# A change to a kernel

A Trainium2 kernel in raw Bass. Each change is traced through the code before it is run; then its result is given, and at the end why.

## The inputs

From the reference program:

~~~python
kernel_name = 'mk_macaron_d2_jaxref_r8_6f1f97'
~~~

The reference program's inputs, by name, type and shape:

~~~text
L0_attn_x: float32 [2, 512, 256]
L0_attn_w_qkv: float32 [256, 768]
L0_attn_w_out: float32 [256, 256]
L0_attn_ln_scale: float32 [16]
L0_attn_ln_bias: float32 [16]
L0_ffn_weight: float32 [256, 256]
L0_ffn_lora_A: float32 [8, 16, 256]
L0_ffn_lora_B: float32 [8, 256, 16]
L0_ffn_router_w: float32 [8, 256]
L1_attn_Wq: float32 [256, 256]
L1_attn_Wk: float32 [256, 256]
L1_attn_Wv: float32 [256, 256]
L1_attn_Wo: float32 [256, 256]
L1_attn_lambda_q1: float32 [8]
L1_attn_lambda_k1: float32 [8]
L1_attn_lambda_q2: float32 [8]
L1_attn_lambda_k2: float32 [8]
L1_attn_subln_weight: float32 [16]
L1_ffn_gate_w: float32 [32, 256]
L1_ffn_w1: float32 [32, 256, 176]
L1_ffn_w2: float32 [32, 176, 256]
L1_ffn_w3: float32 [32, 256, 176]
L1_ffn_sw1: float32 [256, 352]
L1_ffn_sw2: float32 [352, 256]
L1_ffn_sw3: float32 [256, 352]
~~~

## The kernel

This version passes the check below. Parts that the changes do not touch are left out, as marked.

~~~python
from contextlib import ExitStack
import concourse.bass as bass
from concourse import mybir
F32 = mybir.dt.float32
BF16 = mybir.dt.bfloat16
U32 = mybir.dt.uint32
ALU = mybir.AluOpType
ACT = mybir.ActivationFunctionType
AX_X = mybir.AxisListType.X
P = 128
B, N, D = 2, 512, 256
T = B * N // P
TB = N // P
C = D // P
# ... lines 15 to 19 left out
HD = 16
MU = 4
# ... lines 22 to 25 left out
NE, TOPK, CAP, INTER = 32, 6, 256, 176
IH = INTER // 2
IC = 64
IA = INTER - IC
EPAD = NE + 2
SI = 2 * INTER
ROW = D + 1 + NE
SLOTS = NE * CAP
NB = 4
# ... lines 35 to 42 left out
def macaron_kernel(nc, d, out):
    ctx = ExitStack()
    with ctx:
# ... lines 46 to 49 left out
        parts = [nc.dram_tensor(f"parts{n}", [2, B, D // w, KPARTS, w, N], BF16, kind="Internal").ap()
                 for n, w in enumerate((HD, HD // 2))]
# ... lines 52 to 55 left out
        XT = sb("XT", [P, C, B * N])
        V = sb("V", [P, T, D])
        W13 = sb("W13", [P, NE * C * 2 * INTER])
        WF = sb("WF", [P, C, FW - LE + LW])
        LB = sb("LB", [P, D])
        WA = sb("WA", [P, C, 4 * D])
        SW13 = V[:, :, :].rearrange("p t d -> p (t d)")[:, 0:C * 2 * SI].rearrange("p (c n) -> p c n", c=C)
        SW2 = sb("SW2", [P, 3, D])
        GW = sb("GW", [P, C, NE])
        stack_mem = sb("stack_mem", [P, 8192])
        e_mem = sb("e_mem", [P, 4096])
# ... lines 67 to 94 left out
        lgt = sb("lgt", [P, 2, P])
        s4 = sb("s4", [P, 4])
        hs1 = sb("hs1", [P, 2, 32])
        hs2 = sb("hs2", [P, 2, 32])
        hs3 = sb("hs3", [P, 2, 32])
        hs4 = sb("hs4", [P, 2, 32])
        rec = sb("rec", [P, 2, TB, MU])
        amap = sb("amap", [P, TB, MU, HD])
        nm = sb("nm", [P, 2, TB, MU])
        nmr = sb("nmr", [P, TB, MU])
        one = sb("one", [P, 1])
        turn = sb("turn", [P, 1])
        mp = sb("mp", [P, TB, 3, MU], BF16)
        mr = sb("mr", [3 * MU, N], BF16)
        m8 = sb("m8", [P, T])
        rs8 = sb("rs8", [P, T])
        pe_ = sb("pe", [P, T, EPAD])
        rep8 = sb("rep8", [P, T, 8])
        mkb = sb("mkb", [P, T, NE], BF16)
        s8 = sb("s8", [P, T, 8])
        s8z = sb("s8z", [P, T, 8])
        idx = sb("idx", [P, T, 8], U32)
        meta_w = sb("meta_w", [P, NB, 2])
        meta_i = sb("meta_i", [P, NB, 2], U32)
        PS = ctx.enter_context(nc.psum_tensor("PS", [P, 8, 512], F32))
        KS = [stack_mem[:, 2048 * r:2048 * r + 1024].bitcast(BF16).rearrange("p (m t) -> p m t", m=MU) for r in range(4)]
        QS = [stack_mem[:, 2048 * r + 1024:2048 * r + 2048].bitcast(BF16).rearrange("p (m t) -> p m t", m=MU) for r in range(4)]
        E = [e_mem[:, 2048 * r:2048 * r + 2048].rearrange("p (m t) -> p m t", m=MU) for r in range(2)]
# ... lines 123 to 130 stand in the diff
            x, h = r % 2, r // 2 % 2
            return slice(2 * x + h, 2 * x + h + 1)
        FULL = [e_mem[:, 3072 + 512 * r:3584 + 512 * r] for r in range(2)]
        EJ = [mem.rearrange("p (m t) -> p m t", m=MU) for mem in
              (stack_mem[:, 0:2048], stack_mem[:, 2048:4096], e_mem[:, 0:2048], e_mem[:, 2048:4096])]
        RT1 = [e_mem[:, 512 * r:512 * r + 512] for r in range(2)]
        RT2 = [e_mem[:, 1024 + 512 * r:1536 + 512 * r] for r in range(2)]
        ZS = [e_mem[:, 512 * g:512 * g + 512] for g in range(2)]
        ZF = [e_mem[:, 1024 + 512 * g:1536 + 512 * g] for g in range(2)]
        at = [0]
        def take(mem, n):
            at[0] += n
            return mem[:, at[0] - n:at[0]]
        ROUTE = (NE - NB) * C * 2 * INTER
        at[0] = ROUTE
        SRC = take(W13, T * ROW).rearrange("p (t r) -> p t r", t=T)
        rpe = take(W13, TB * EPAD).rearrange("p (t e) -> p t e", t=TB)
        mk = take(W13, TB * NE).rearrange("p (t e) -> p t e", t=TB)
        wt = take(W13, TB * NE).rearrange("p (t e) -> p t e", t=TB)
        at[0] = 0
        XB = [take(stack_mem, 2 * ROW).rearrange("p (s r) -> p s r", s=2) for _ in range(NB)]
        W2E = [take(stack_mem, 512).rearrange("p (i n) -> p i n", i=2) for _ in range(NB)]
        XBT = [take(stack_mem, 512).rearrange("p (c s) -> p c s", c=C) for _ in range(2)]
        OB = [take(stack_mem, 512).rearrange("p (s n) -> p s n", s=2) for _ in range(NB)]
        at[0] = 0
        HSH = [take(e_mem, SI) for _ in range(2)]
        GSH = [take(e_mem, SI) for _ in range(2)]
# ... lines 158 to 164 stand in the diff
        WFF = WF[:, :, :].rearrange("p c n -> p (c n)")
        rms = take(WFF, 4 * P).rearrange("p (k h) -> p k h", k=4)
        HSQ = [take(WFF, P).rearrange("p (t d) -> p t d", t=TB) for _ in range(2)]
        AHEAD = 28
        UNITS = 16
        SIDE_ROW = dict(xt0=200, xt1=204, out0=212, out1=216, ln0=236, ln1=240, route=256)
        def row_bank(z):
            return 3 + (z + sum(at_row <= z for at_row in SIDE_ROW.values())) % 3
        def side_bank(name):
            z = SIDE_ROW[name]
            return 3 + (z + sum(at_row < z for at_row in SIDE_ROW.values())) % 3
        FLOG = [PS[:, 2 * h + 1, P:2 * P].rearrange("p (t e) -> p t e", t=TB) for h in range(2)]
        LOG = [[PS[:, bank, P:2 * P].rearrange("p (t e) -> p t e", t=TB) for bank in banks] for banks in ((4, 6), (side_bank("route"), 6))]
        POS = [[PS[:, bank, o:o + TB * NE].rearrange("p (t e) -> p t e", t=TB) for bank, o in where]
               for where in (((5, 0), (7, 0)), ((side_bank("route"), 2 * P), (7, 0)))]
        LOGITS = ((4, 6), (side_bank("route"), 6))
        MT = PS[0:3 * MU, 7, 0:N // 2].bitcast(BF16)
        STORED = 16 * (3 + KPARTS)
        STACK = 16 * 2 * len(RUNS)
        names = """ident_in x_in0 x_in1 x_in2 x_in3 ffw_in attn0_in attn1_in shared_in sw13_in w13_in const_in lam_in
        pool_const init_rows dve_self pool_self final_store
        ln_var0 ln_rstd0 xn_ready0 xt_psum0 xt_ready0 ln_var1 ln_rstd1 xn_ready1 xt_psum1 xt_ready1
        ff_pad ff_log ff_lcopy ff_lt ff_shift ff_exp ff_a ff_acopy ff_g ff_gt ff_z ff_out ff_done
        a0_proj a0_v a0_rope a0_sum a0_mean a0_center a0_square a0_var a0_rstd a0_norm a0_full
        sp_psum sp_high sp_rest sp_mid sp_parts sp_stored00 sp_stored01 sp_stored10 sp_stored11
        u0_scores u0_square u0_far u0_masked u0_e u0_av u0_os u0_ot u0_rec u0_rows u0_va
        att_ready0 att_ready1 wo_psum0 wo_psum1 res_done0 res_done1
        a1_v_psum a1_v stack_pad01 stack_pad23 lam_sum lam_exp rms_var rms_rstd u1_sq u1_sum w13_tail
# ... lines 193 to 198 left out
        e_h e_silu e_g e_out e_ob pool_turn y_added0 y_added1 y_sum""".split()
        S = {n: sem(n) for n in names}
        stk = [sem(f"stack_in{r}") for r in range(4)]
        block = ctx.enter_context(nc.Block())
        def bc(ap, shape, dim):
            return ap.unsqueeze(dim).broadcast_to(shape)
        LN_TURN = [0, 1, 3, 4, 5, 7]
        @block.sync
        def _(sp):
            for q in range(4):
                sp.dma_start(X[:, 2 * q:2 * q + 2, :], d["x"][2 * P * q:2 * P * (q + 1), :]
                             .rearrange("(t p) d -> p t d", p=P)).then_inc(S[f"x_in{q}"], 16)
            sp.dma_start(ident[:, :], d["ident"]).then_inc(S["ident_in"], 16)
            sp.dma_start(WF[:, :, 0:FW], d["wf"]).then_inc(S["ffw_in"], 16)
            sp.dma_start(LB[:, :], d["lb"]).then_inc(S["ffw_in"], 16)
            for dst, src in ((mask, "mask"), (trif, "trif"), (slot0, "slot0"), (tok, "tok")):
                sp.dma_start(dst[:, :], d[src]).then_inc(S["const_in"], 16)
            for dst, src in ((rope_c, "rope_c"), (rope_s, "rope_s"), (empty, "empty")):
                sp.dma_start(dst[:, :, :], d[src]).then_inc(S["const_in"], 16)
            sp.dma_start(WA[:, :, :], d["wa0"]).then_inc(S["attn0_in"], 16)
            for j, name in enumerate(("ln_scale", "ln_bias")):
                sp.dma_start(lnsb[:, j:j + 1], bc(d[name], [P // HD, HD], 0)).then_inc(S["attn0_in"], 16)
            sp.dma_start(SW2[:, :, :], d["sw2"]).then_inc(S["shared_in"], 16)
            sp.dma_start(GW[:, :, :], d["gw"]).then_inc(S["shared_in"], 16)
            for j, name in enumerate(("lq1", "lk1", "lq2", "lk2")):
                sp.dma_start(lamv[:, j, :], bc(d[name], [P, 8], 0)).then_inc(S["lam_in"], 16)
            sp.dma_start(subw[:, :], bc(d["subln"], [P // HD, HD], 0)).then_inc(S["lam_in"], 16)
            slots = xbuf.rearrange("(e s p) r -> p e s r", s=2, p=P)
            sp.wait_ge(S["const_in"], 16 * 7)
            for s in range(2):
                sp.dma_start(slots[:, :, s, :], bc(empty[:, s, :], [P, NE, ROW], 1)).then_inc(S["init_rows"], 16)
# ... lines 230 to 235 stand in the diff
                    for dst, x, c in ((QS, 0, cq), (KS, 1, ck)):
                        src = parts[n][x, b, bass.ds(g * MU, MU), c:c + count, :, :]
                        sp.dma_start(dst[slot][w * first:w * (first + count), :, :],
                                     src.rearrange("m c i t -> (c i) m t")).then_inc(stk[slot], 16)
            def store_part(n, b, h, c):
                w = parts[n].shape[4]
                maps = slice(h * (P // w), (h + 1) * (P // w))
                for x in range(2):
                    ready = T + 4 * b + 2 * h + x + 1 if n else TB * (b + 1)
                    sp.wait_ge(S[("sp_high", "sp_mid", "sp_parts")[c]], ready)
                    for slot in range(c, KPARTS if x else 3, 3):
                        sp.dma_start(parts[n][x, b, maps, slot, :, :], PT[b][c][:, 2 * x + h, :])\
                            .then_inc(S[f"sp_stored{b}{h}"], 16)
            def parts_stored(n, b, h):
                sp.wait_ge(S[f"sp_stored{b}{h}"], STORED * (n + 1))
            def experts(n):
                def load(e, k, first=False):
                    if not (first and n == 0):
                        sp.wait_ge(S["e_meta"], n * NE + e - NB + 1)
                        sp.wait_ge(S["e_xbt_psum"], n * NE + e - NB + 1)
                        sp.wait_ge(S["e_out"], n * NE + e - NB + 1)
                    sp.dma_start(XB[k], xbuf[bass.ds(e * CAP, CAP), :].rearrange("(s p) r -> p s r", p=P))\
                        .then_inc(S[f"e_xb{k}"], 16)
                    sp.dma_start(W2E[k][0:IH, 0, :], d["w2"][bass.ds(e * IH, IH), 0:D]).then_inc(S[f"e_w2{k}"], 16)
                    sp.dma_start(W2E[k][IH:IA, 0, :], d["w2"][bass.ds(e * IH, IA - IH), D:]).then_inc(S[f"e_w2{k}"], 16)
                    for s in range(2):
                        sp.dma_start(W2E[k][s * IC:(s + 1) * IC, 1, :], d["w2"][bass.ds(e * IH + (IA - IH), IC), D:])\
                            .then_inc(S[f"e_w2{k}"], 16)
                for r in range(2):
# ... lines 265 to 271 stand in the diff
            def store_tiles(n):
                for t in range(T):
                    sp.wait_ge(S["s_y"], n * T + t + 1)
                    sp.dma_start(y_dram[n][0][t * P:(t + 1) * P, :], X[:, t, :]).then_inc(S["y_stored"], 16)
            def load_sum(n):
                for k, dst in enumerate((X, XN)):
                    sp.wait_ge(S[f"y_added{k}"], 16 * NE * (n + 1))
                    for q in range(4):
                        sp.dma_start(dst[:, 2 * q:2 * q + 2, :], y_dram[n][k][2 * P * q:2 * P * (q + 1), :]
                                     .rearrange("(t p) d -> p t d", p=P)).then_inc(S[f"x_in{q}"], 16)
            def store_half(n, b, h):
                for c in range(3):
                    store_part(n, b, h, c)
            def load_unit0(u):
                b, g = u // 4, u % 4
                if g % 2 == 0:
                    parts_stored(0, b, g // 2)
                if u >= 2:
                    sp.wait_ge(S["u0_scores"], 8 * u - 8)
                load_stack(0, 2 + u % 2, g, b)
            store_half(0, 0, 0)
            load_unit0(0)
            load_unit0(1)
            store_half(0, 0, 1)
            store_half(0, 1, 0)
            load_unit0(2)
# ... lines 298 to 308 stand in the diff
            sp.dma_start(WA[:, :, :], d["wa1"]).then_inc(S["attn1_in"], 16)
            store_tiles(0)
            experts(0)
            load_sum(0)
            for s in range(2):
                sp.dma_start(slots[:, :, s, D:], bc(empty[:, s, D:], [P, NE, ROW - D], 1)).then_inc(S["init_rows"], 16)
            def max_rows(u, slot):
                sp.wait_ge(S["u1_mr"], u + 1)
                sp.dma_start(QS[slot][96:99, :, :], mr[:, :]).then_inc(S["u1_mrow"], 16)
            def load_unit(u):
                load_stack(1, u % 4, u % 8, u // 8)
            store_half(1, 0, 0)
            parts_stored(1, 0, 0)
            load_unit(0)
            store_half(1, 0, 1)
            load_unit(1)
            load_unit(2)
            max_rows(0, 0)
            store_half(1, 1, 0)
            load_unit(3)
            max_rows(1, 1)
            store_half(1, 1, 1)
            for b in range(B):
                for h in range(2):
                    if b + h:
                        parts_stored(1, b, h)
            for u in range(UNITS - 4):
                sp.wait_ge(S["u1_scores"], 16 * u + 16)
# ... lines 337 to 344 stand in the diff
            sp.dma_start(SW13, d["sw13"]).then_inc(S["sw13_in"], 16)
            store_tiles(1)
            experts(1)
            load_sum(1)
            rows = out.rearrange("b n d -> (b n) d")
            for q in range(4):
                sp.wait_ge(S["y_sum"], 4 + q + 1)
                sp.dma_start(rows[2 * P * q:2 * P * (q + 1), :].rearrange("(t p) d -> p t d", p=P), X[:, 2 * q:2 * q + 2, :])\
                    .then_inc(S["final_store"], 16)
            sp.wait_ge(S["final_store"], 64)
        @block.tensor
        def _(pe):
            mm = nc.tensor.matmul
            def transpose_pair(turn, b, i, ready, value, bank=None):
                pe.wait_ge(ready, value)
                q = 2 * b + i
                for c in range(C):
                    for h in range(2):
                        o = c * 256 + h * P
                        last = nc.tensor.transpose(PS[:, q if bank is None else bank, o:o + P],
                                                   XN[:, 2 * q + h, c * P:(c + 1) * P], ident[:, :])
                last.then_inc(S[f"xt_psum{b}"], 1)
            def ln_pair(n, b, i, bank=None):
                transpose_pair(LN_TURN[n], b, i, S[f"xn_ready{b}"], TB * n + 2 * i + 2, bank)
            def ln_transposes(n, b):
                for i in range(2):
                    ln_pair(n, b, i)
            def xt_wait(turn, b, i):
# ... lines 373 to 375 left out
            def tile_logits(bank, b, weights):
                for c in range(C):
                    for i in range(TB):
                        last = mm(PS[32 * i:32 * i + 32, bank, 0:P], weights[:, c, :], xt(c, TB * b + i),
                                  start=(c == 0), stop=(c == C - 1), skip_group_check=True)
# ... lines 381 to 387 left out
            def ff_lora(n, b):
                for c in range(C):
                    last = mm(PS[:, 2 * b, :], WF[:, c, D:D + LE * RANK], XT[:, c, b * N:(b + 1) * N],
                              start=(c == 0), stop=(c == C - 1))
# ... lines 392 to 398 left out
            def ff_base(b):
                for i in range(TB):
                    for c in range(C):
                        mm(PS[:, 4 + 2 * b + i // 2, (i % 2) * D:(i % 2 + 1) * D], xt(c, TB * b + i), WF[:, c, 0:D],
                           start=(i % 2 == 0 and c == 0), stop=False, skip_group_check=True)
            def ff_add(n, b):
                pe.wait_ge(S["ff_z"], 2 * n + b + 1)
                for i in range(TB):
                    last = mm(PS[:, 4 + 2 * b + i // 2, (i % 2) * D:(i % 2 + 1) * D], ZS[b][:, i * P:(i + 1) * P], LB[:, :],
                              start=False, stop=True, skip_group_check=True)
# ... lines 409 to 430 left out
            def out_tile(k, b, i, h, bank=None):
                xt_wait(2 + 4 * k, b, i)
                for c in range(C):
                    last = mm(PS[:, 4 + 2 * b + i if bank is None else bank, h * D:(h + 1) * D], xt(c, TB * b + 2 * i + h), WA[:, c, 3 * D:],
                              start=(c == 0), stop=(c == C - 1))
# ... lines 436 to 479 left out
            def attn0():
# ... lines 481 to 483 left out
                for s in range(T + 3):
# ... lines 485 to 487 left out
                    if s < T:
# ... lines 489 to 492 left out
                        for o, lo, hi in ((4, 0, 2 * D), (5, 2 * D, 3 * D)):
                            for c in range(C):
                                last = mm(PS[:, o + 2 * (s % 2), 0:hi - lo], xt(c, s), WA[:, c, lo:hi],
                                          start=(c == 0), stop=(c == C - 1))
# ... lines 497 to 506 left out
                def scores(u, j, hp):
# ... lines 508 to 517 left out
                    for k in range(2):
                        m = 2 * hp + k
                        last = mm(PS[:, bank + k, 0:N - j * P], KS[slot][:, m, j * P:(j + 1) * P],
                                  QS[slot][:, m, j * P:N], start=True, stop=True)
                    last.then_inc(S["u0_scores"], 1)
                def av(u, j):
# ... lines 524 to 529 left out
                    for m in range(MU):
                        last = mm(PS[32 * m:32 * m + 32, 6, j * P:N], VA[:, u % 2, j, m, :],
                                  EJ[j][:, m, 0:N - j * P], start=(j == 0), stop=(j == TB - 1),
                                  skip_group_check=True)
# ... lines 534 to 569 left out
            def positions(n, h):
                pe.wait_ge(S[f"g_mask{h}"], n + 1)
                for i in range(TB):
                    t = TB * h + i
                    for k in range(t + 1):
                        last = mm(POS[n][h][:, i, :], (ones if k < t else tri)[:, :], mkb[:, k, :],
                                  start=(k == 0), stop=(k == t))
                last.then_inc(S[f"g_pos{h}"], 1)
            def first_half(n, t):
                q = n * T + t
                for k in range(2):
                    if t >= 2:
                        pe.wait_ge(S["s_g"], q - 1)
                    for c in range(C):
                        last = mm(PS[:, 2 * k + t % 2, 0:SI], xt(c, t), SW13[:, c, k * SI:(k + 1) * SI],
                                  start=(c == 0), stop=(c == C - 1))
                last.then_inc(S["s_h"], 1)
            def shared(n):
                def second_half(t):
# ... lines 589 to 592 left out
                    for k in range(3):
                        w = min(P, SI - k * P)
                        last = nc.tensor.transpose(PS[0:w, 4, k * P:(k + 1) * P], GSH[t % 2][:, k * P:k * P + w], ident[:, :])
                    last.then_inc(S["s_gt_psum"], 1)
                    pe.wait_ge(S["s_gt"], q + 1)
                    if t >= 1:
                        pe.wait_ge(S["s_y"], q)
                    for k in range(3):
                        w = min(P, SI - k * P)
                        last = mm(PS[:, 5, 0:D], GTS[0:w, k, :], SW2[0:w, k, :], start=(k == 0), stop=(k == 2))
                    last.then_inc(S["s_out"], 1)
                if n == 0:
                    pe.wait_ge(S["sw13_in"], 16)
                    first_half(0, 0)
                    first_half(0, 1)
                    positions(0, 1)
                pe.wait_ge(S["g_weight0"], n + 1)
                for t in range(T):
                    second_half(t)
                    if t + 2 < T:
                        first_half(n, t + 2)
            def experts(n):
                def turn_x(e, k, h, fresh=False):
                    pe.wait_ge(S[f"e_xb{k}"], 16 * (NE // NB) * n + 16 * (h + 1))
                    if not fresh:
                        pe.wait_ge(S["e_xbt"], NE * n + e - 1)
                    for c in range(C):
                        for s in range(2):
                            last = nc.tensor.transpose(PS[:, k % 2, c * 256 + s * P:c * 256 + (s + 1) * P],
                                                       XB[k][:, s, c * P:(c + 1) * P], ident[:, :])
                    last.then_inc(S["e_xbt_psum"], 1)
# ... lines 624 to 646 stand in the diff
                    pe.wait_ge(S[f"e_w2{k}"], 64 * (NE // NB) * n + 64 * (h + 1))
                    if not fresh:
                        pe.wait_ge(S["e_ob"], NE * n + e)
                    for s in range(2):
                        mm(PS[:, 6 + s, 0:D], GEA[k % 2][0:IA, s * P:(s + 1) * P], W2E[k][0:IA, 0, :], start=True, stop=False)
                    for s in range(2):
                        rows = slice(s * IC, (s + 1) * IC)
                        last = mm(PS[:, 6 + s, 0:D], GEC[k % 2][rows, :], W2E[k][rows, 1, :], start=False, stop=True)
# ... lines 655 to 671 stand in the diff
                    for k in range(NB):
                        step(NB * h + k, k, h)
                for k in range(NB):
                    step(NE - NB + k, k, NE // NB - 1, last=True)
                down(NE - 1, NB - 1, NE // NB - 1, False)
            def attn1():
                ln_transposes(4, 0)
                pe.wait_ge(S["attn1_in"], 16)
                for r in range(8):
                    b, half, x = r // 4, r // 2 % 2, r % 2
                    if r == 4:
                        ln_transposes(4, 1)
                    xt_wait(LN_TURN[4], b, 1)
                    if r >= 2:
                        pe.wait_ge(S["sp_rest"], T + r - 1)
                    for c in range(C):
                        last = mm(PS[:, 6 + r % 2, :], WA[:, c, x * D + half * P:x * D + (half + 1) * P],
                                  XT[:, c, b * N:(b + 1) * N], start=(c == 0), stop=(c == C - 1))
                    last.then_inc(S["sp_psum"], 1)
                def project_v(t):
                    if t >= 2:
                        pe.wait_ge(S["a1_v"], t - 1)
                    for c in range(C):
                        last = mm(PS[:, t % 2, 0:D], xt(c, t), WA[:, c, 2 * D:3 * D], start=(c == 0), stop=(c == C - 1))
                    last.then_inc(S["a1_v_psum"], 1)
                def bank_free(bank, z, side=None):
                    for back in range(z - 1, max(z - 4, -1), -1):
                        for name, ready, value in (("xt0", "xt_ready0", 13), ("xt1", "xt_ready0", 14), ("out0", "res_done0", 3),
# ... lines 700 to 706 left out
                def row_scores(z):
# ... lines 708 to 712 left out
                    mm(PS[:, row_bank(z), :], QS[slot][0:96, x % MU, x // MU * P:(x // MU + 1) * P], KS[slot][0:96, x % MU, :],
# ... lines 714 to 722 left out
                def av(u, j):
                    pe.wait_ge(S["u1_exp"], 16 * u + 4 * j + 4)
                    for m in range(MU):
                        last = mm(PS[32 * m:32 * m + 32, 6, :], VA[:, u % 2, j, m // 2, :], E[j % 2][:, m, :],
                                  start=(j == 0), stop=(j == TB - 1), skip_group_check=True)
# ... lines 728 to 760 left out
                def unit(u):
                    pe.wait_ge(S["u1_mrow"], 16 * u + 16)
                    pe.wait_ge(S["u1_va"], u + 1)
                    for j in range(TB):
# ... lines 765 to 772 left out
                        for m in range(MU):
# ... lines 774 to 776 left out
                            mm(PS[:, y % 3, :], KS[u % 4][0:99, m, j * P:(j + 1) * P], QS[u % 4][0:99, m, :],
# ... lines 778 to 819 left out
        def _(dve):
# ... lines 821 to 826 left out
            def add_sums(n, q):
                dve.wait_ge(S[f"x_in{q}"], 16 * (3 + 2 * n))
                pair = slice(2 * q, 2 * q + 2)
                v.tensor_tensor(X[:, pair, :], X[:, pair, :], XN[:, pair, :], ALU.add).then_inc(S["y_sum"], 1)
            def moments(n, b):
                tiles = slice(TB * b, TB * b + TB)
# ... lines 833 to 1029 left out
            def shift(n, h):
                t4 = slice(TB * h, TB * h + TB)
# ... lines 1032 to 1034 left out
            def choose(n, h):
                t4 = slice(TB * h, TB * h + TB)
# ... lines 1037 to 1049 left out
            def place(n, h):
                t4 = slice(TB * h, TB * h + TB)
                dve.wait_ge(S[f"g_pos{h}"], n + 1)
                ch.link(v.scalar_tensor_tensor(mk[:, :, :], POS[n][h], float(CAP), mk[:, :, :], ALU.is_lt, ALU.mult))
# ... lines 1054 to 1066 left out
            def shared(n):
                def gate(t):
                    q = n * T + t
                    dve.wait_ge(S["s_silu"], q + 1)
                    if t >= 2:
                        dve.wait_ge(S["s_gt_psum"], q - 1)
                    v.tensor_tensor(GSH[t % 2], HSH[t % 2], PS[:, 2 + t % 2, 0:SI], ALU.mult).then_inc(S["s_g"], 1)
                def add(t):
                    dve.wait_ge(S["s_out"], n * T + t + 1)
                    v.scalar_tensor_tensor(X[:, t, :], PS[:, 5, 0:D], 0.5, X[:, t, :], ALU.mult, ALU.add)\
                        .then_inc(S["s_y"], 1)
                gate(0)
                gate(1)
                for t in range(T):
                    add(t)
                    if t + 2 < T:
                        gate(t + 2)
            def experts(n):
                def turned(e, k, fresh=False):
                    dve.wait_ge(S["e_xbt_psum"], NE * n + e + 1)
                    if not fresh:
                        dve.wait_ge(S["e_h"], 2 * (NE * n + e) - 2)
                    v.tensor_copy(XBT[k % 2], PS[:, k % 2, :].rearrange("p (c s) -> p c s", c=C)).then_inc(S["e_xbt"], 1)
                def step(e, k, h, first=False, last=False):
                    dve.wait_ge(S[f"e_xb{k}"], 16 * (NE // NB) * n + 16 * (h + 1))
                    if not first:
                        dve.wait_ge(S[f"y_added{k % 2}"], 32 * (NE // 2 * n + 2 * h + k // 2 - 1))
                        dve.wait_ge(S["e_ob"], NE * n + e - NB + 1)
                    v.tensor_scalar(meta_w[:, k, :], XB[k][:, :, bass.ds(D + 1 + e, 1)].rearrange("p s o -> p (s o)"),
                                    0.5, None, ALU.mult)
                    v.tensor_copy(meta_i[:, k, :], XB[k][:, :, D]).then_inc(S["e_meta"], 1)
                    if not (last and k == NB - 1):
# ... lines 1099 to 1108 stand in the diff
                with dve.Fori(1, NE // NB - 1) as h:
                    for k in range(NB):
                        step(NB * h + k, k, h)
                for k in range(NB):
                    step(NE - NB + k, k, NE // NB - 1, last=True)
            def attn1():
                for b in range(B):
                    for q in (2 * b, 2 * b + 1):
                        add_sums(0, q)
                        dve.wait_ge(S["y_sum"], q + 1)
                        last = stats(q)
                    ch.link(last)
                    moments(4, b)
                    norm(4, b)
                for r in range(8):
                    rest(T + r, r % 2, PS[:, 6 + r % 2:7 + r % 2, :], PT[r // 4][0][:, qk_part(r), :], 1)
                def maximum(z):
                    w, x = z // 16, z % 16
                    if x == 0 and w >= 2:
                        dve.wait_ge(S["u1_split"], w - 1)
                    dve.wait_ge(S["u1_max"], z + 1)
                    v.tensor_reduce(nm[:, w % 2, x // MU, x % MU:x % MU + 1], PS[:, row_bank(z), :],
                                    AX_X, ALU.max, negate=True).then_inc(S["u1_maxed"], 1)
                def head_rows(b, g):
                    return XN[:, TB * b:TB * b + TB, g * 32:(g + 1) * 32]
                def head_sums(b, g):
                    for k in range(2):
                        last = v.tensor_reduce(rms[:, k, :].rearrange("p (t h) -> p t h", t=T)[:, TB * b:TB * b + TB, 2 * g:2 * g + 2],
# ... lines 1137 to 1146 left out
                def inverse_rms(b):
                    h = slice(TB * 16 * b, TB * 16 * (b + 1))
# ... lines 1149 to 1152 left out
                def scale_rows(b):
                    h = slice(TB * 16 * b, TB * 16 * (b + 1))
# ... lines 1155 to 1158 left out
                    for q in (2 * b, 2 * b + 1):
                        h = slice(32 * q, 32 * q + 32)
# ... lines 1161 to 1235 left out
        def _(act):
            act_fn = nc.scalar.activation
            def evacuate_pair(turn, b, i, bank, scale=1.0):
                act.wait_ge(S[f"xt_psum{b}"], 2 * turn + i + 1)
                q = 2 * b + i
                act_fn(XT[:, :, q * 256:(q + 1) * 256], PS[:, bank, :].rearrange("p (c t) -> p c t", c=C), ACT.Copy,
# ... lines 1242 to 1245 left out
            def deviation(n, b):
                tiles = slice(TB * b, TB * b + TB)
                act.wait_ge(S[f"ln_var{b}"], n + 1)
                act_fn(rstd[:, tiles], rv[:, tiles], ACT.Sqrt).then_inc(S[f"ln_rstd{b}"], 1)
            def ff_copy_logits(n, b):
                act.wait_ge(S["ff_log"], 2 * n + b + 1)
                act_fn(lgt[:, b, :], PS[:, 2 * b + 1, 0:P], ACT.Copy).then_inc(S["ff_lcopy"], 1)
            def ff_exp(n, b):
                act.wait_ge(S["ff_shift"], 2 * n + b + 1)
                act_fn(ep[:, :, 0:LE], el[:, :, :], ACT.Exp).then_inc(S["ff_exp"], 1)
            def ff_copy_lora(n, b):
                act.wait_ge(S["ff_a"], 2 * n + b + 1)
                act_fn(ZF[b], PS[:, 2 * b, :], ACT.Copy).then_inc(S["ff_acopy"], 1)
# ... lines 1259 to 1274 left out
            def copy_logits(n, h):
                act.wait_ge(S[f"g_log{h}"], n + 1)
                act_fn(lgt[:, h, :], PS[:, LOGITS[n][h], 0:P], ACT.Copy).then_inc(S[f"g_lcopy{h}"], 1)
            def exp(n, h):
                probs = pe_[:, TB * h:TB * h + TB, 0:NE]
                act.wait_ge(S[f"g_shift{h}"], n + 1)
                act_fn(probs, probs, ACT.Exp).then_inc(S[f"g_exp{h}"], 1)
            def copy_rows(h):
                for t in range(TB * h, TB * h + TB):
                    act_fn(SRC[:, t, 0:D], XN[:, t, :], ACT.Copy).then_inc(S["g_copy"], 1)
            def post0():
# ... lines 1286 to 1306 left out
                act_fn(lam[:, 1:3], m4[:, 0:2], ACT.Exp).then_inc(S["lam_exp"], 1)
# ... lines 1308 to 1316 left out
            def split_high(q, dst, full):
                act_fn(dst, full, ACT.Copy).then_inc(S["sp_high"], 1)
            def split_mid(q, r, dst, n):
                act.wait_ge(S["sp_rest"], q + 1)
                act_fn(dst, R1[r].rearrange("p (x t) -> p x t", x=n), ACT.Copy).then_inc(S["sp_mid"], 1)
            def attn0():
                act.wait_ge(S["attn0_in"], 48)
                for s in range(T + 4):
                    if s < T:
                        act.wait_ge(S["a0_proj"], s + 1)
                        act_fn(V[:, s, :], PS[:, 5 + 2 * (s % 2), 0:D], ACT.Copy).then_inc(S["a0_v"], 1)
# ... lines 1328 to 1330 left out
                    if 0 <= t < T:
# ... lines 1332 to 1334 left out
                        act_fn(FULL[t % 2], PS[:, t % 2, :], ACT.Identity, bias=lnsb[:, 1:2], scale=lnsb[:, 0:1])\
# ... lines 1336 to 1340 left out
                    if 0 <= t < T:
# ... lines 1342 to 1344 left out
                        act_fn(SQ[t % 2], Y4[t % 4], ACT.Square).then_inc(S["a0_square"], 1)
                    t = s - 2
                    if 0 <= t < T:
# ... lines 1348 to 1350 left out
                        act_fn(hs4[:, t % 2, :], hs3[:, t % 2, :], ACT.Sqrt).then_inc(S["a0_rstd"], 1)
# ... lines 1352 to 1354 left out
                def output(u):
# ... lines 1356 to 1358 left out
                    act_fn(OS[:, u % 2, :], PS[:, 6, :], ACT.Copy).then_inc(S["u0_os"], 1)
                for u in range(8):
                    for j in range(TB):
                        if u == 0 and j == 1:
                            act.wait_ge(S["sp_parts"], T)
                        for hp in range(2):
# ... lines 1365 to 1369 left out
                            act_fn(EJ[j][:, 2 * hp:2 * hp + 2, 0:N - j * P], PS[:, bank:bank + 2, 0:N - j * P],
                                   ACT.Square).then_inc(S["u0_square"], 1)
                        if j == 1:
# ... lines 1373 to 1376 left out
                            act_fn(far, far, ACT.Square).then_inc(S["u0_far"], 1)
# ... lines 1378 to 1380 left out
            def shared(n):
                def silu(t):
                    q = n * T + t
                    act.wait_ge(S["s_h"], q + 1)
                    if t >= 2:
                        act.wait_ge(S["s_g"], q - 1)
                    act_fn(HSH[t % 2], PS[:, t % 2, 0:SI], ACT.Silu).then_inc(S["s_silu"], 1)
                silu(0)
                silu(1)
                for t in range(T):
                    q = n * T + t
                    act.wait_ge(S["s_gt_psum"], q + 1)
                    if t:
                        act.wait_ge(S["s_out"], q)
                    act_fn(GTS[:, 0:2, :], PS[:, 4, 0:2 * P].rearrange("p (k t) -> p k t", k=2), ACT.Copy)
                    act_fn(GTS[0:SI - 2 * P, 2, :], PS[0:SI - 2 * P, 4, 2 * P:3 * P], ACT.Copy).then_inc(S["s_gt"], 1)
                    if t + 2 < T:
                        silu(t + 2)
            def experts(n):
                def weigh(e, k, h, fresh):
                    act.wait_ge(S["e_out"], NE * n + e + 1)
                    act.wait_ge(S["e_meta"], NE * n + e + 1)
                    if not fresh:
                        act.wait_ge(S[f"y_added{k % 2}"], 32 * (NE // 2 * n + 2 * h + k // 2 - 1))
                    for s in range(2):
                        last = act_fn(OB[k][:, s, :], PS[:, 6 + s, 0:D], ACT.Copy, scale=meta_w[:, k, s:s + 1])
                    last.then_inc(S["e_ob"], 1)
                def step(e, k, h, first=False, fresh_h=False):
                    before = k - 1 if k else NB - 1
# ... lines 1410 to 1417 stand in the diff
                    step(k, k, 0, True)
                for k in range(NB):
                    step(NB + k, k, 1, fresh_h=True)
                with act.Fori(2, NE // NB) as h:
                    for k in range(NB):
                        step(NB * h + k, k, h)
                weigh(NE - 1, NB - 1, NE // NB - 1, False)
            def attn1():
                act.wait_ge(S["e_xbt_psum"], NE)
                act.wait_ge(S["e_meta"], NE)
                act_fn(stack_mem[64:96, 0:4096], ident[64:96, 0:1].broadcast_to([32, 4096]), ACT.Copy)
                for r in range(2):
                    last = act_fn(KS[r][96:128, :, :].rearrange("p m t -> p (m t)"), one[96:128, 0:1].broadcast_to([32, MU * N]),
                                  ACT.Copy)
                last.then_inc(S["stack_pad01"], 1)
                deviation(4, 0)
                evacuate_xt(LN_TURN[4], 0)
                deviation(4, 1)
                def mid_part(r):
                    split_mid(T + r, r % 2, PT[r // 4][1][:, qk_part(r), :], 1)
                for r in range(9):
                    if r == 4:
                        evacuate_xt(LN_TURN[4], 1)
                    if r == 2:
                        mid_part(1)
                    if r < 8:
                        act.wait_ge(S["sp_psum"], T + r + 1)
# ... lines 1445 to 1447 left out
                for r in (2, 3):
                    last = act_fn(KS[r][96:128, :, :].rearrange("p m t -> p (m t)"), one[96:128, 0:1].broadcast_to([32, MU * N]),
                                  ACT.Copy)
                last.then_inc(S["stack_pad23"], 1)
                act_fn(lam[:, 4:5], one[:, 0:1], ACT.Exp)
                def copy_v(t):
                    act.wait_ge(S["a1_v_psum"], t + 1)
                    act_fn(V[:, t, :], PS[:, t % 2, 0:D], ACT.Copy).then_inc(S["a1_v"], 1)
                def max_rows(w):
# ... lines 1457 to 1459 left out
                    act_fn(mr[:, :], MT, ACT.Copy).then_inc(S["u1_mr"], 1)
                def output(u):
# ... lines 1462 to 1464 left out
                    act_fn(OS[:, u % 2, :], PS[:, 6, :], ACT.Copy).then_inc(S["u1_os"], 1)
                def rms_root(b):
                    h = slice(TB * 16 * b, TB * 16 * (b + 1))
                    act.wait_ge(S["rms_var"], b + 1)
                    act_fn(rms[:, 0:2, h], rms[:, 0:2, h], ACT.Sqrt).then_inc(S["rms_rstd"], 1)
# ... lines 1470 to 1489 left out
                def unit(u):
                    for j in range(TB):
                        if 4 * u + j >= 2:
                            act.wait_ge(S["u1_av"], 4 * u + j - 1)
                        for m in range(MU):
                            y = 16 * u + 4 * j + m
                            act.wait_ge(S["u1_scores"], y + 1)
                            act_fn(E[j % 2][:, m, :], PS[:, y % 3, :], ACT.Exp, scale=SCALE1).then_inc(S["u1_exp"], 1)
# ... lines 1498 to 1521 left out
        def _(pool):
# ... lines 1523 to 1540 left out
            def attn0():
                for s in range(T + 4):
# ... lines 1543 to 1554 left out
                    if 0 <= t < T:
                        cols = slice((t % TB) * P, (t % TB + 1) * P)
                        split_low(t, t % 2, PT[t // TB][1][:, :, cols], PT[t // TB][2][:, :, cols], 4)
                pool.wait_ge(S["a0_v"], T)
                for u in range(8):
# ... lines 1560 to 1562 left out
                    src = V[:, TB * b:TB * b + TB, g * (MU * HD):(g + 1) * (MU * HD)].rearrange("p i (m e) -> p i m e", m=MU)
                    p.tensor_tensor(VA[:, par, :, :, 0:HD], src, one[:, :].unsqueeze(2).unsqueeze(3)
# ... lines 1565 to 1575 left out
            def experts(n):
                def add(e, k, h, first=False):
                    if not (first and n == 0 and k == 0):
                        pool.wait_ge(S["pool_turn"], NE * n + e)
                    pool.wait_ge(S["e_ob"], NE * n + e + 1)
                    if not (first and k < 2):
# ... lines 1582 to 1593 left out
            def attn1():
# ... lines 1595 to 1599 left out
                def stage_v(u):
# ... lines 1601 to 1603 left out
                    src = V[:, TB * b:TB * b + TB, g * 32:(g + 1) * 32].rearrange("p i (m e) -> p i m e", m=2)
                    p.tensor_tensor(VA[:, par, :, 0:2, 0:HD], src, one[:, :].unsqueeze(2).unsqueeze(3)
# ... lines 1606 to 1646 left out
def kernel(**inputs):
# ... lines 1648 to 1665 left out
    w13 = np.concatenate([i["L1_ffn_w1"], i["L1_ffn_w3"]], 2)
    arrays["w13"] = w13.reshape(NE, C, P, 2 * INTER).transpose(2, 0, 1, 3).reshape(P, -1)
    arrays["w2"] = i["L1_ffn_w2"].reshape(NE, 2, IH, D).transpose(0, 2, 1, 3).reshape(NE * IH, 2 * D)
    arrays["sw13"] = rows(np.concatenate([i["L1_ffn_sw1"], i["L1_ffn_sw3"]], 1))
    arrays["sw2"] = rows(np.concatenate([i["L1_ffn_sw2"], np.zeros((3 * P - SI, D), f)], 0))
# ... lines 1671 to 1673 left out
    arrays["slot0"] = np.tile(np.arange(NE, dtype=f) * CAP + 1, (P, 1))
# ... lines 1675 to 1690 left out
~~~

## The check

Each version is built for the chip and then run in the instruction-level simulator with its race detector on. The run must end, and the outputs must be finite and agree with the reference within bounds. A version can fail by a data race, a semaphore race, a deadlock, NaN or inf, wrong values, a read of memory that it has not written, or a refusal by the build. The simulator fills memory that was never written with NaN and refuses most reads of bytes that still belong to an earlier tile. The race detector takes semaphore waits and drains, with what follows from them, as order. Queue order serves between TensorE's matmuls and transposes, except in the row-tile case below; on another engine it does not order a compute instruction's write after an earlier compute instruction's read, whatever the distance. It also counts as data races, when nothing orders them, two engines on one PSUM bank and 32-partition quadrant, reads included; two matmuls from different row tiles of one tiling mode into one bank and quadrant; and two Pool instructions in which different Q7 cores both read or both write the same 16 partitions, the cores being counted from each operand's start partition. A wait on an engine's compute instruction covers its earlier compute instructions. Most reads of SBUF or PSUM bytes last written under another tensor's name are refused, padding included.

## Change 1, to the kernel above

~~~diff
--- before.py
+++ after.py
@@ -123,8 +123,8 @@
         Y4 = [stack_mem[:, 512 * r:512 * r + 512] for r in range(4)]
         SQ = [stack_mem[:, 2048 + 512 * r:2560 + 512 * r] for r in range(2)]
         R1 = [W13[:, 6144 + 512 * r:6656 + 512 * r] for r in range(2)]
-        SCRATCH = 7168
-        PIECES = 8
+        SCRATCH = 21
+        PIECES = 7
         PT = [[W13[:, 1024 * (3 * b + c):1024 * (3 * b + c + 1)].bitcast(BF16).rearrange("p (x t) -> p x t", x=4)
                for c in range(3)] for b in range(B)]
         def qk_part(r):
@@ -158,7 +158,7 @@
         GTS = take(e_mem, 3 * P).rearrange("p (k t) -> p k t", k=3)
         at[0] = 0
         HEA = [take(e_mem, CAP) for _ in range(2)]
-        HEC = [take(e_mem, P) for _ in range(2)]
+        HEC = [take(e_mem, CAP)[0:IC, :] for _ in range(2)]
         GEA = [take(e_mem, CAP) for _ in range(2)]
         GEC = [take(e_mem, P) for _ in range(2)]
         at[0] = 0
@@ -230,6 +230,11 @@
             for n in range(2):
                 sp.dma_start(y_dram[n][1].rearrange("(t p) d -> p t d", p=P), bc(empty[:, 0, 0:D], [P, T, D], 1))\
                     .then_inc(S["init_rows"], 16)
+            def load_weights(lo, hi, name):
+                dst = W13[:, lo * SI:hi * SI].rearrange("p (k n) -> p k n", n=SI)
+                src = d["w13"][:, lo * SI:hi * SI].rearrange("p (k n) -> p k n", n=SI)
+                for to, at_col, width in ((0, 0, INTER), (INTER, INTER + IA, IC), (INTER + IC, INTER, IA)):
+                    sp.dma_start(dst[:, :, to:to + width], src[:, :, at_col:at_col + width]).then_inc(S[name], 16)
             def load_stack(n, slot, g, b):
                 w = parts[n].shape[4]
                 for first, count, cq, ck in RUNS:
@@ -265,7 +270,7 @@
                     sp.wait_ge(S[f"g_scatter{r}"], (n + 1) * 4 * TOPK * 16)
                 for k in range(NB):
                     load(k, k, True)
-                sp.dma_start(W13[:, ROUTE:], d["w13"][:, ROUTE:]).then_inc(S["w13_tail"], 16)
+                load_weights(ROUTE // SI, NE * C, "w13_tail")
                 with sp.Fori(1, NE // NB) as h:
                     for k in range(NB):
                         load(NB * h + k, k)
@@ -298,11 +303,8 @@
             store_half(0, 1, 1)
             for u in range(3, 8):
                 load_unit0(u)
-            sp.dma_start(W13[:, 0:SCRATCH], d["w13"][:, 0:SCRATCH]).then_inc(S["w13_in"], 16)
-            q = (ROUTE - SCRATCH) // 2
-            for j in range(2):
-                cols = slice(SCRATCH + j * q, SCRATCH + (j + 1) * q)
-                sp.dma_start(W13[:, cols], d["w13"][:, cols]).then_inc(S["w13_in"], 16)
+            load_weights(0, SCRATCH, "w13_in")
+            load_weights(SCRATCH, ROUTE // SI, "w13_in")
             for b in range(B):
                 sp.wait_ge(S[f"wo_psum{b}"], 2)
             sp.dma_start(SW13, d["sw13"]).then_inc(S["sw13_in"], 16)
@@ -337,8 +339,7 @@
                 load_unit(u + 4)
                 max_rows(u + 2, (u + 2) % 4)
                 if u < PIECES:
-                    q = SCRATCH // PIECES
-                    sp.dma_start(W13[:, u * q:(u + 1) * q], d["w13"][:, u * q:(u + 1) * q]).then_inc(S["w13_in"], 16)
+                    load_weights(u * SCRATCH // PIECES, (u + 1) * SCRATCH // PIECES, "w13_in")
             max_rows(14, 2)
             max_rows(15, 3)
             sp.wait_ge(S["u1_va"], UNITS)
@@ -624,23 +625,20 @@
                 def weights(e, c, lo, width):
                     at_e = e * (C * SI) + c * SI + lo
                     return W13[:, at_e:at_e + width]
-                def up_last(e, k, fresh):
+                def up(e, k, fresh):
                     pe.wait_ge(S["e_xbt"], NE * n + e + 1)
                     if e == NE - NB:
-                        pe.wait_ge(S["w13_tail"], 16 * (n + 1))
+                        pe.wait_ge(S["w13_tail"], 48 * (n + 1))
                     if not fresh:
                         pe.wait_ge(S["e_g"], 2 * (NE * n + e) - 2)
-                    for x in range(2):
+                    for x, lo in enumerate((0, INTER + IC)):
                         for c in range(C):
-                            for t in range(2):
-                                mm(PS[t * IC:(t + 1) * IC, 2 + 2 * (k % 2) + x, CAP:CAP + P],
-                                   weights(e, c, x * INTER + IA, IC), XBT[k % 2][:, c, t * P:(t + 1) * P],
-                                   start=(c == 0), stop=(c == C - 1), skip_group_check=True)
-                def up(e, k):
-                    for x in range(2):
-                        for c in range(C):
-                            last = mm(PS[:, 2 + 2 * (k % 2) + x, 0:CAP], weights(e, c, x * INTER, P), XBT[k % 2][:, c, :],
-                                      start=(c == 0), stop=(c == C - 1), skip_group_check=True)
+                            last = mm(PS[0:IA, 2 + 2 * (k % 2) + x, 0:CAP], weights(e, c, lo, IA), XBT[k % 2][:, c, :],
+                                      start=(c == 0), stop=(c == C - 1))
+                        if x == 0:
+                            for c in range(C):
+                                last = mm(PS[:, 2 + 2 * (k % 2), CAP:2 * CAP], weights(e, c, IA, P), XBT[k % 2][:, c, :],
+                                          start=(c == 0), stop=(c == C - 1))
                         last.then_inc(S["e_h"], 1)
                 def down(e, k, h, fresh):
                     pe.wait_ge(S["e_g"], 2 * (NE * n + e) + 2)
@@ -655,17 +653,14 @@
                     last.then_inc(S["e_out"], 1)
                 def step(e, k, h, first=False, last=False):
                     before, after = k - 1 if k else NB - 1, (k + 1) % NB
-                    up(e, k)
+                    up(e, k, first and k < 2)
                     if not (last and k == NB - 1):
                         turn_x(e + 1, after, h + (k + 1) // NB, first and k == 0)
                     if not (first and k == 0):
                         down(e - 1, before, h if k else h - 1, first and k == 1)
-                    if not (last and k == NB - 1):
-                        up_last(e + 1, after, first and k == 0)
-                pe.wait_ge(S["w13_in"], 48 + 16 * PIECES * n)
+                pe.wait_ge(S["w13_in"], 96 + 48 * PIECES * n)
                 pe.wait_ge(S["s_y"], T * (n + 1))
                 turn_x(0, 0, 0, True)
-                up_last(0, 0, True)
                 for k in range(NB):
                     step(k, k, 0, first=True)
                 for h in range(1, NE // NB - 1):
@@ -1099,10 +1094,15 @@
                         turned(e + 1, k + 1, first and k == 0)
                     if not (first and k < 2):
                         dve.wait_ge(S["e_out"], NE * n + e - 1)
-                    for x, (dst, src, cols) in enumerate(((GEA, HEA, slice(0, CAP)), (GEC, HEC, slice(CAP, CAP + P)))):
-                        dve.wait_ge(S["e_silu"], 2 * (NE * n + e) + x + 1)
-                        dve.wait_ge(S["e_h"], 2 * (NE * n + e) + 2)
-                        v.tensor_tensor(dst[k % 2], src[k % 2], PS[:, 3 + 2 * (k % 2), cols], ALU.mult).then_inc(S["e_g"], 1)
+                    dve.wait_ge(S["e_silu"], 2 * (NE * n + e) + 1)
+                    for x in range(2):
+                        last_c = v.tensor_tensor(GEC[k % 2][x * IC:(x + 1) * IC, :], HEC[k % 2][:, x * P:(x + 1) * P],
+                                                 PS[IC:2 * IC, 2 + 2 * (k % 2), CAP + x * P:CAP + (x + 1) * P], ALU.mult)
+                    last_c.then_inc(S["e_g"], 1)
+                    dve.wait_ge(S["e_silu"], 2 * (NE * n + e) + 2)
+                    dve.wait_ge(S["e_h"], 2 * (NE * n + e) + 2)
+                    v.tensor_tensor(GEA[k % 2][0:IA, :], HEA[k % 2][0:IA, :], PS[0:IA, 3 + 2 * (k % 2), 0:CAP], ALU.mult)\
+                        .then_inc(S["e_g"], 1)
                 turned(0, 0, True)
                 for k in range(NB):
                     step(k, k, 0, first=True)
@@ -1410,8 +1410,8 @@
                     act.wait_ge(S["e_h"], 2 * (NE * n + e) + 1)
                     if not (first and k < 2):
                         act.wait_ge(S["e_g"], 2 * (NE * n + e) - 2)
-                    for dst, cols in ((HEA, slice(0, CAP)), (HEC, slice(CAP, CAP + P))):
-                        act_fn(dst[k % 2], PS[:, 2 + 2 * (k % 2), cols], ACT.Silu).then_inc(S["e_silu"], 1)
+                    act_fn(HEC[k % 2], PS[0:IC, 2 + 2 * (k % 2), CAP:2 * CAP], ACT.Silu).then_inc(S["e_silu"], 1)
+                    act_fn(HEA[k % 2][0:IA, :], PS[0:IA, 2 + 2 * (k % 2), 0:CAP], ACT.Silu).then_inc(S["e_silu"], 1)
                     if not (first and k == 0):
                         weigh(e - 1, before, h if k else h - 1, first or (fresh_h and k == 0))
                 for k in range(NB):
~~~

### Trace

1. Hunks in diff order.
- SCRATCH becomes 21 (units of SI = 352 columns) and PIECES becomes 7.
- HEC becomes two [64, 256] views in `e_mem`.
- New `load_weights` issues three DMAs per call, permuting the columns inside each 352-column block.
- The tail load uses it, on `w13_tail`.
- The first `w13_in` load becomes two calls.
- The per-unit reload becomes seven pieces.
- PE: `up_last` goes, and `up` writes banks 2/4 and 3/5. `w13_tail` and `w13_in` thresholds change.
- DVE: two GEC products read banks 2/4 on partitions 64 to 127, then one GEA product reads banks 3/5.
- ACT: HEC Silu reads partitions 0 to 63 at columns 256 to 511, then HEA Silu reads partitions 0 to 111 at columns 0 to 255.

2. Column permutation. INTER=176, IA=112, IC=64. Block columns 0..175 hold w1. Columns 176..239 take source 288..351, the last 64 of w3. Columns 240..351 take source 176..287, the first 112 of w3. In `up`, `weights(e, c, 0, 112)` is the w1 head, and `weights(e, c, 112, 128)` covers 112..239, which is w1 tail then w3 tail. `lo = INTER + IC = 240`, width 112, is the w3 head. All three agree with the layout, so partitions 0..63 of the second group are the w1 tail and 64..127 the w3 tail.

3. Ranges and counts. ROUTE = 28·704 = 19712, and ROUTE/352 = 56. NE·C = 64. The first load covers blocks 0..20 and 21..55, the tail 56..63, with no gap. `w13_in` gets 2·3·16 = 96 before n=0, then 7·48 = 336 for n=1, matching `96 + 48 * PIECES * n`. The tail gets 48 per n, matching `48 * (n + 1)`. Pieces are blocks 3u to 3u+3 for u=0..6, ending at column 7392. R1 ends at 7168 and PT at 6144, so all scratch is reloaded. Can piece 6 (6336..7391) meet live R1 or PT data? The reloads follow `parts_stored(1, b, h)` for every remaining half, whose stores waited on `sp_high`, `sp_mid` and `sp_parts`. Columns 7168..7391 belong to expert 10 of round 0, whose reads finish before attention 1 begins. Closed.

4. `e_mem` space: HEA 0..511, HEC 512..1023, GEA 1024..1535, GEC 1536..1791, under 4096. GEC now overlays GTS (1408..1791). GTS is last read by PE for `s_out`, DVE's `add` follows on `s_y`, and PE waits `T * (n + 1)` on `s_y` before `turn_x(0, ...)`, from which `e_h` and then the writers follow. No stale reader remains.

5. PSUM accumulation. Bank 2, k=0: group columns 0..255 on partitions 0..111 runs c=0 start, c=1 stop. Only then does group 256..511 start. Its first_mm clears bits, not data, and the first group is already complete. Bank 3 has a single group. Each has 256 fp32 columns, within a bank. All use K=128, hence one row tile. `last.then_inc(S["e_h"], 1)` lies in the x loop, giving two increments per expert.

6. Progress. With q = NE·n + e, `up(e)` needs `e_xbt` q+1. DVE produces it in its step e-1 through `turned(e)`, which needs `turn_x(e)` in PE step e-1 and `e_h` ≥ 2q-2, both already issued without needing `e_g` of e-1. For e=2, `e_g` ≥ 2 means expert 0 is consumed. For e=16 of n=0 it is 30, all of expert 14. For e=31 it is 60, expert 29. Only k<2 of the first trip skips this wait, after `s_y`. No cycle appears.

7. Operand legality. GEC product: HEC at SBUF partition 0, PSUM input at partition 64, output at 0 or 64, all 64 partitions. There is one SBUF tensor input and one PSUM tensor input, so the rule about two SBUF inputs in different quadrants does not apply and only one input is from PSUM. GEC rows x·64.. with 128 columns are what `down` takes as `GEC[k % 2][rows, :]`. GEA rows 0..111 are what `GEA[k % 2][0:IA, ...]` reads. Nothing unwritten is read.

8. Data order on DVE. `e_silu` ≥ 2q+1 gives HEC written, and through ACT's `e_h` ≥ 2q+1 both bank-2 groups finished. The second wait, `e_silu` ≥ 2q+2, covers HEA, and `e_h` ≥ 2q+2 covers bank 3. HEC is rewritten for q+2 only after `e_g` ≥ 2(q+2)-2 = 2q+2. Values are properly ordered.

9. Does the bank rule hold between ACT and DVE? Expert 0, k=0, n=0: ACT runs `act_fn(HEC[0], PS[0:IC, 2, 256:512])`, raises `e_silu` to 1, then immediately `act_fn(HEA[0][0:IA, :], PS[0:IA, 2, 0:CAP])`, with no wait between. DVE waits `e_silu` ≥ 1, then reads `PS[IC:2 * IC, 2, CAP + x * P:...]`. ACT's second read covers partitions 0..111 of bank 2, quadrants 0 to 3. DVE's covers 64..127 of bank 2, quadrants 2 and 3. Quadrants 2 and 3 are common.

10. Does anything order those two? DVE's later `e_silu` ≥ 2 wait stands after its bank-2 reads. ACT's only `e_g` wait is for 2q-2 (absent for k<2 of the first trip), concerning expert e-2. DVE's earlier waits (`e_xbt_psum`, `e_xb`, and `e_h`, `y_added`, `e_ob` and `e_out` of older experts) do not depend on this HEA Silu. So neither access follows the other. The Trainium skill's PSUM page says a ScalarE read with a VectorE read of one bank and quadrant collides even on disjoint columns. The removed code read bank 3 on DVE while ACT read bank 2, so the overlap is new. It recurs at e=1 on bank 4, e=16 on bank 2 and e=31 on bank 4.

11. Other pairs. PE writing bank 3 (x=1) runs beside ACT's bank-2 reads: different banks. DVE's bank-3 read waits on `e_h` 2q+2. PE's next write to bank 2 waits on `e_g` 2q+2 at expert e+2, and both ACT reads precede that. These are clean.

12. Weighing: layout, counts, space and values hold. The one fault is the unordered ACT and DVE reads of bank 2 (or 4) in quadrants 2 and 3, present for every expert from the first and independent of schedule. The race detector should report it as a PSUM bank conflict.

Verdict before the run: it fails with a data race (chance of passing: 4 in 100).

### Result

The version failed with a data race.

~~~text
PsumBankConflict: PSUM bank conflict (core 0): DVE READ(PS) and the earlier Activation READ(PS) both use PSUM bank 2, partitions 64-95, and nothing orders them: the earlier instruction is Activation instruction #207 and engine DVE is only synchronized with Activation instructions through #206.
Prior Instruction I-7860 : ACT Activation out=[dt.float32@e_mem_set:[[4096, 112], [1, 256]]] in=[dt.float32@PS_set+1024:[[4096, 112], [1, 256]], 0, 1, 0] func=ActivationFunctionType.Silu  update:S[e_silu]++1
Current Instruction I-5874 : DVE TensorTensor wait:S[e_silu]>=1 out=[dt.float32@e_mem_set+1536:[[4096, 64], [1, 128]]] in=[dt.float32@e_mem_set+512:[[4096, 64], [1, 128]], dt.float32@PS_set+263424:[[4096, 64], [1, 128]]] op=AluOpType.mult 
~~~

## Trying a fix

Steps 9 and 10 found this: Activation #207 is the `HEA` Silu on bank 2, partitions 0-111; DVE's `GEC` product waits only for `e_silu` >= 1, hence #206. That product must wait for expert `e`'s second `e_silu`. Moving the existing wait up supplies it in both rounds.

~~~diff
--- before.py
+++ after.py
@@ -1095,10 +1095,9 @@
                     if not (first and k < 2):
                         dve.wait_ge(S["e_out"], NE * n + e - 1)
-                    dve.wait_ge(S["e_silu"], 2 * (NE * n + e) + 1)
+                    dve.wait_ge(S["e_silu"], 2 * (NE * n + e) + 2)
                     for x in range(2):
                         last_c = v.tensor_tensor(GEC[k % 2][x * IC:(x + 1) * IC, :], HEC[k % 2][:, x * P:(x + 1) * P],
                                                  PS[IC:2 * IC, 2 + 2 * (k % 2), CAP + x * P:CAP + (x + 1) * P], ALU.mult)
                     last_c.then_inc(S["e_g"], 1)
-                    dve.wait_ge(S["e_silu"], 2 * (NE * n + e) + 2)
                     dve.wait_ge(S["e_h"], 2 * (NE * n + e) + 2)
                     v.tensor_tensor(GEA[k % 2][0:IA, :], HEA[k % 2][0:IA, :], PS[0:IA, 3 + 2 * (k % 2), 0:CAP], ALU.mult)\
~~~

Both ACT reads of bank 2 or 4 now precede both DVE reads of it, for every expert. ACT reaches its second Silu on `e_h` and the `e_g` of expert e-2 alone, so the stronger wait closes no cycle. Counts, columns and space are unchanged. The remaining risk is a fault that the early stop hid, such as a later reuse of `e_mem` or a count in round 1; the printed waits show none. Chance of passing: 87 in 100.

The patched version passed the check.

The pass confirms that the patch cures this conflict in the simulator; the patched version was not run on a chip. It gives up the overlap of the `GEC` products with the `HEA` Silu. One word of the forecast is false, "alone": in ACT's queue `weigh` of expert e-2 also comes first, with its waits on `e_out`, on `e_meta` and, where it is not fresh, on `y_added` of an older expert. None of them needs DVE's products of expert e, so still no cycle closes.

## Why change 1 failed

The rule comes from the Trainium skill's PSUM page and the check: two engines on one bank and quadrant conflict, reads included, even at disjoint columns. The kernel before the change had DVE multiply from bank `3 + 2 * (k % 2)` while ACT read bank `2 + 2 * (k % 2)`, so the two never shared a bank there. A chip would be exposed too: the page measured ScalarE-read with VectorE-read raising `PSUM_COLLISION` and mostly wrong data.

The trace in hindsight. The verdict was right, and steps 9 and 10 decided it; both hold. The patched version changes only DVE's `e_silu` waits. Its pass supports, in the simulator, the trace's findings on column permutation, the `w13_in` and `w13_tail` counts, the `e_mem` overlay, progress and operand legality (steps 2 to 8), and on the other bank pairs of step 11. No run tested those hunks alone. The trace named no second fault, and none showed once the first was gone.

To carry over. When a change moves an operand into a PSUM bank that another engine also reads or writes, check that each access of that engine to the shared bank and 32-partition quadrants is ordered before or after the new one. Of its engine's compute instructions, a wait on the compute instruction that produces the other operand covers only that one and the earlier ones.
